# A change to a kernel

A Trainium2 kernel in raw Bass. Each change is traced through the code before it is run; then its result is given, and at the end why.

## The inputs

The reference program's inputs, by name, type and shape:

~~~text
L0_attn_x: float32 [8, 1024, 256]
L0_attn_Wq: float32 [256, 256]
L0_attn_bq: float32 [256]
L0_attn_Wk: float32 [256, 256]
L0_attn_bk: float32 [256]
L0_attn_Wv: float32 [256, 256]
L0_attn_bv: float32 [256]
L0_attn_Wp: float32 [256, 256]
L0_attn_bp: float32 [256]
L0_attn_rel_bias_table: float32 [32, 16]
L0_ffn_col_emb: float32 [16, 256]
L0_ffn_gate_w1: float32 [256, 128]
L0_ffn_gate_b1: float32 [128]
L0_ffn_gate_w2: float32 [128, 16]
L0_ffn_gate_b2: float32 [16]
L0_ffn_W_cols: float32 [16, 256, 64]
L0_ffn_b_cols: float32 [16, 64]
L0_ffn_proj_w: float32 [1024, 256]
L0_ffn_proj_b: float32 [256]
L0_ffn_ln_g: float32 [256]
L0_ffn_ln_b: float32 [256]
~~~

## The kernel

This version passes the check below. Parts that the changes do not touch are left out, as marked.

~~~python
from contextlib import ExitStack
import numpy as np
import concourse.bass as bass
from concourse import mybir
from concourse.alu_op_type import AluOpType as ALU
F32 = mybir.dt.float32
BF16 = mybir.dt.bfloat16
ACT = mybir.ActivationFunctionType
AX = mybir.AxisListType
P = 128
B, T, C = 8, 1024, 256
H, D = 16, 16
GH = 4
NG = H // GH
NT = T // P
CT = 2
CH = CT * P
NC = T // CH
KC = C // P
E = 16
N = 64
EM = E * N // P
BUCKETS = 32
LOWEST = -3.0e38
OFF = -1.0e30
STACK = 6 * D
Q_PARTS = (0, 0, 0, 1, 1, 2)
K_PARTS = (0, 1, 2, 0, 1, 0)
LEAD = NG + 1
HALF = 512
EXTRA = E
QKV = 3 * C + EXTRA
STEPS = [
# ... lines 34 to 37 left out
NS = len(STEPS)
SLOTS = NS * GH
BIASED = [0, 1, 2, 6, 7, 8, 9]
LAST_STEP = (2, NS - 1)
RING = 3
PROBS = 4
SETUP = 4
ROW_TILES = [
# ... lines 46 to 53 left out
EARLY, LATE = range(3), range(3, len(ROW_TILES))
ALL_ROWS = [(h, k) for ks in (EARLY, LATE) for h in range(GH) for k in ks]
FIRST_LATE = (0, LATE[0])
MIDDLE, LAST = (3, 5, 6), (4, 7, 8, 9)
FIRST_ROWS = [(h, k) for ks in (EARLY, MIDDLE, LAST) for h in range(GH) for k in ks]
FIRST_MIDDLE, FIRST_LAST = (0, MIDDLE[0]), (0, LAST[0])
SHEARED = 32
PV_AFTER = 8
SPREAD = 4
SHEAR = 3 * P
N_OFF = 512
CHOSEN_STEPS = 8
NORM_STEPS = 5
M_PIECE = 2
C_PIECES = CT * EM // M_PIECE
N_PIECES = 2
BESIDE = {1: [('columns', 3)],
# ... lines 71 to 83 left out
          17: [('hidden', None)],
          19: [('v', 1)],
          21: [('gate', None), ('o_turn', 0)],
          23: [('cast', 0)],
          25: [('left', 0), ('middle', 0)],
          26: [('y_turn', 0)],
          28: [('load_k', None), ('project_begun', 0)],
          29: [('project', 0)],
          30: [('cast', 1)],
          31: [('left', 1)],
          32: [('y_turn', 1)],
          34: [('middle', 1)],
          35: [('project_begun', 1)],
          37: [('project', 1)]}
OPENING = [("columns", 0), ("columns", 1), ("columns", 2)]
NEURONS = [("neurons", (k, m)) for k in range(EM // N_PIECES) for m in range(N_PIECES)]
FIRST = ["stats", "center", "x_turn", "qk_begun 0", "qk 0", "qk_begun 1", "qk 1", "turn 1", "v 0", "v 1",
         "hidden", "gate"]
BETWEEN = ["next center", "cast 0", "left 0", "choose", "cast 1", "left 1", "next x_turn", "middle 0", "later stats", "tie",
           "middle 1", "next qk_begun 0", "next qk 0", "choice", "next qk_begun 1", "next qk 1", "next v 0",
           "next turn 1", "next v 1", "next hidden", "mask_turn", "next gate"]
CLOSING = [("load", None), ("load_v", None), ("neurons", (0, 0)), ("neurons", (0, 1)), ("pv", NS - 1), ("o_out", 1),
           ("neurons", (1, 0)), ("neurons", (1, 1)), ("neurons", (2, 0)), ("shift", None),
           ("stats", None), ("choose", None), ("neurons", (2, 1)), ("neurons", (3, 0)), ("finish", None),
           ("neurons", (3, 1)), ("tie", None), ("o_turn", 1), ("shift_turn", None), ("center", None)]
FRONT = {"x_turn", "qk_begun", "qk", "v", "hidden", "gate", "choose", "tie", "cast", "left", "middle"}
FRONT_AHEAD = {"stats", "center"}
FRONT_BEHIND = {"choice", "mask_turn"}
FFN = {"ffn_in", "skip", "neurons"}
FFN_LATER = {"columns", "y2_stats", "finish", "rest_in"}
BANKED = {"x_turn", "qk", "v", "gate", "mask_turn", "o_turn", "shift_turn",
          "columns", "y_turn", "project"}
PE_TIME = {"score": 2, "pv": 9, "columns": 9, "neurons": 10, "x_turn": 4, "qk": 9, "v": 9, "qk_begun": 9,
           "project_begun": 9, "hidden": 9, "mask_turn": 2, "o_turn": 4, "y_turn": 4,
           "project": 9}
DVE_TIME = {"score": 2, "center": 7, "qk": 7, "v": 5, "gate": 1, "choose": 3, "tie": 4, "choice": 3,
            "y2_stats": 10, "mask_turn": 3, "left": 6, "o_turn": 6, "project": 6, "finish": 7, "stats": 10}
def with_rows(plan, first, last, rows):
    spare, most = [], 0
    for at, (stage, arg) in enumerate(plan):
        if first <= at < last:
            dve = 8 if (stage, arg) == ("columns", C_PIECES - 1) else DVE_TIME.get(stage, 0)
            most += PE_TIME.get(stage, 0) - dve + (SPREAD if stage == "score" else 0)
        spare.append(most)
    whole, placed, out = max(spare[first:last]), 0, []
    for at, p in enumerate(plan):
        if at == first:
            out += [("row", row) for row in rows[:2]]
            placed = 2
        if at == last:
            out += [("row", row) for row in rows[placed:]]
            placed = len(rows)
        out.append(p)
        while first <= at < last and placed < len(rows) * spare[at] // whole:
            out.append(("row", rows[placed]))
            placed += 1
    return out
NEEDS = {"qk_begun": "x_turn", "qk": "x_turn", "v": "x_turn", "hidden": "x_turn",
         "project_begun": "y_turn", "project": "y_turn",
         "y_turn": "o_turn", "y2_stats": "columns"}
class Order:
    def __init__(self):
        self.stages, self.banks, self.rings, self.used = [], 0, 0, {}
    def add(self, stage, g, arg=None):
        needs = self.used.get(NEEDS.get(stage))
        if stage == "turn":
            needs = self.used["qk", arg]
        if stage == "gate":
            needs = self.used["hidden"]
        if stage == "pv":
            needs = self.used["score", arg]
        self.stages.append((stage, g, arg, self.banks, self.rings, needs))
        ringed = stage in ("score", "neurons", "hidden")
        self.used[stage] = self.rings if ringed else self.banks
        self.used[stage, arg[0] if stage == "score" else arg] = self.used[stage]
        self.banks += stage in BANKED and not (stage == "columns" and arg < C_PIECES - 1)
        self.rings += ringed and not (stage == "neurons" and arg[1] < N_PIECES - 1)
def iteration(batch):
    o = Order()
    for g in range(NG):
        has_front = batch + (g + LEAD) // NC < B
        has_ffn = batch + (g + 2) // NC < B
        has_later = batch + (g + 1) // NC < B
        has_next = not (batch == B - 1 and g == NG - 1)
        has_load = batch < B - 1 or g + 2 < NG
        plan = list(OPENING)
        for i in range(SLOTS):
            s, h = divmod(i, GH)
            plan.append(("score", (s, h)))
            if i >= PV_AFTER and (i - PV_AFTER) % GH == 0:
                done = (i - PV_AFTER) // GH
                plan.append(("pv", done))
                if done == LAST_STEP[0]:
                    plan.append(("o_out", 0))
            plan += [(stage, arg + 2 * (g == 0) if stage in ("y_turn", "project_begun", "project") else arg)
                     for stage, arg in BESIDE.get(i, [])]
        plan += [("pv", s) for s in range((SLOTS - 1 - PV_AFTER) // GH + 1, NS - 1)]
        plan += CLOSING
        def here(stage):
            return (has_front if stage in FRONT
                    else batch + (g + LEAD + 1) // NC < B if stage in FRONT_AHEAD
                    else batch + (g + LEAD - 1) // NC < B if stage in FRONT_BEHIND else has_ffn if stage in FFN else has_later if stage in FFN_LATER
                    else has_next if stage in ("widen", "shift", "shift_turn")
                    else has_load if stage in ("load_q", "load_k", "load", "load_v")
                    else (g == NG - 1 or (g == 0 and batch > 0)) if stage in ("y_turn", "project_begun", "project")
                    else True)
        plan = [(stage, arg) for stage, arg in plan if here(stage)]
        if has_next:
            plan = with_rows(plan, 0, plan.index(("shift", None)), ALL_ROWS)
        for stage, arg in plan:
            o.add(stage, g + (stage in FRONT_AHEAD) - (stage in FRONT_BEHIND), arg)
    if batch == B - 1:
        for k in range(NC // 2, NC):
            o.add("y_turn", NG - 1, k)
            o.add("project_begun", NG - 1, k)
            o.add("project", NG - 1, k)
    return o
def prologue():
    o = Order()
    def add(stage, g):
        stage, *arg = stage.removeprefix("next ").removeprefix("later ").split()
        o.add(stage, g, int(arg[0]) if arg else None)
    def between(g, beside):
        for stage in BETWEEN:
            at = g + {"next": 1, "later": 2}.get(stage.split()[0], 0)
            if at < 0:
                add(stage, at)
            for stage, at, arg in beside.get(stage, []):
                o.add(stage, at, arg)
    def spread(stages, rows):
        done = 0
        for at, (stage, g, arg) in enumerate(stages):
            o.add(stage, g, arg)
            upto = len(rows) * (at + 1) // len(stages)
            for row in rows[done:upto]:
                o.add("row", -1, row)
            done = upto
    def each(g, text):
        return [(stage, g, int(arg[0]) if arg else None) for stage, *arg in map(str.split, text.split(", "))]
    for stage in FIRST:
        add(stage, -LEAD)
        if stage == "x_turn":
            o.add("stats", -4)
    between(-5, {"next gate": [("skip", -2, None)]})
    between(-4, {"next v 1": [("load_q", -2, None), ("load_k", -2, None)]})
    between(-3, {"next v 1": [("load_part", -2, 2)]})
    early, last = GH * len(EARLY), GH * len(LAST)
    rows = FIRST_ROWS[:early], FIRST_ROWS[early:-last], FIRST_ROWS[-last:]
    neurons = [[(stage, g, arg) for stage, arg in NEURONS] for g in (-2, -1)]
    columns = [("columns", -1, k) for k in range(C_PIECES)]
    spread(each(-2, "cast 0, left 0, middle 0, cast 1, left 1, middle 1") + [("load_part", -2, 3)], [])
    spread(neurons[0] + each(-1, "center"), rows[0])
    spread(each(-2, "choose, load_v") + each(-1, "x_turn, qk_begun 0, qk 0") + each(-2, "tie")
           + each(-1, "qk_begun 1, qk 1") + each(-2, "choice") + each(-1, "v 0, v 1, load_q, load_k, rest_in")
           + each(-2, "mask_turn") + each(-1, "hidden, gate"), rows[1])
    spread(columns + each(-1, "choose, cast 0, left 0, middle 0, y2_stats, ffn_in, cast 1, left 1, middle 1, tie, "
                          "load, skip, widen, load_v") + [("stats", 0, None)] + neurons[1][:4], rows[2])
    spread([("shift", -1, None)] + neurons[1][4:] + each(-1, "finish, shift_turn") + [("center", 0, None)], [])
    return o
def layer_kernel(nc, a, out):
    ctx = ExitStack()
    with ctx:
        def sb(name, shape, dt=F32):
            return ctx.enter_context(nc.sbuf_tensor(name, shape, dt))
        def pb(name, shape, dt=F32):
            return ctx.enter_context(nc.psum_tensor(name, shape, dt))
        def sem(name):
            return ctx.enter_context(nc.semaphore(name))
        kept_d = nc.dram_tensor("kept_d", (B, NC, P, 2, CT * C), F32, kind="Internal").ap()
        parts_d = nc.dram_tensor("parts_d", (B, 3, 2 * KC, P, T), BF16, kind="Internal").ap()
        v_d = nc.dram_tensor("v_d", (B, P, NT, C), F32, kind="Internal").ap()
        rest_d = nc.dram_tensor("rest_d", (B, P, NT, C), F32, kind="Internal").ap()
        offsets_d = nc.dram_tensor("offsets_d", (2, H, N_OFF), F32, kind="Internal").ap()
        turns_d = nc.dram_tensor("turns_d", (NC, P, 2, CH), F32, kind="Internal").ap()
        sheared_d = nc.dram_tensor("sheared_d", (2, H, SHEARED, SHEAR), F32, kind="Internal").ap()
        ident = sb("ident", [P, P])
# ... lines 260 to 281 left out
        stats = sb("stats", [P, CT, 6])
# ... lines 283 to 291 left out
        def normed(g):
            return (skip, ffn_t) if g == -LEAD else (xn, xn_t)
        rest = sb("rest", [P, CT, C])
        qk = sb("qk", [P, 2, KC, CH])
# ... lines 296 to 300 left out
        gate_in = sb("gate_in", [P, CT, E])
        gate_th = sb("gate_th", [P, CT, E])
        logits = sb("logits", [P, CT, E])
        top = sb("top", [P, CT])
        tied = sb("tied", [P, CT, E])
        ranked = sb("ranked", [P, CT, E])
        first = sb("first", [P, CT])
        others = sb("others", [P, CT, E])
# ... lines 309 to 333 left out
        o_sb = sb("o_sb", [P, HALF])
        inv = sb("inv", [P, 4, GH])
        y = sb("y", [P, NT, C])
        y_t = sb("y_t", [P, KC, CH])
# ... lines 338 to 341 left out
        bank_pair = [pb(f"bank{i}", [P, 512]) for i in range(2)]
# ... lines 343 to 353 left out
        cast = sem("cast")
        offsets_made = sem("offsets_made")
        offsets_out = sem("offsets_out")
# ... lines 357 to 359 left out
        bank_filled = [sem(f"bank_filled{i}") for i in range(2)]
        bank_drained = [sem(f"bank_drained{i}") for i in range(2)]
# ... lines 362 to 387 left out
        lo_ready = sem("lo_ready")
# ... lines 389 to 392 left out
        chosen = sem("chosen")
# ... lines 394 to 410 left out
        o_out = sem("o_out")
        inv_ready = sem("inv_ready")
        rest_in_done = [sem(f"rest_in{i}") for i in range(2)]
        result_out = [sem(f"result_out{i}") for i in range(2)]
        parts_of_run = [(prologue(), -1)] + [(iteration(b), b) for b in range(B)]
        def run(engine, body):
            banks, rings = 0, 0
            for order, b in parts_of_run:
                body(order.stages, b, (banks // 2 + SETUP, banks % 2), (rings, rings % RING))
                banks += order.banks
                rings += order.rings
        def bank_use(bank_n, use):
            return (use + bank_n[1]) % 2, bank_n[0] + (use + bank_n[1]) // 2
        def projected(b, g):
            return b if g == NG - 1 else b - 1
        def chunk_of(b, g):
            n = g + LEAD
            if isinstance(b, int) and b < 0:
                return n // NC, n % NC, n
            fb, c = b + n // NC, n % NC
            return fb, c, fb * NC + c
        def ffn_of(b, g, ahead):
            m = g + ahead
            if isinstance(b, int) and b < 0:
                return m // NC, m % NC, m
            fb, c = b + m // NC, m % NC
            return fb, c, fb * NC + c
        def next_group(b, g):
            ab, ag = (0, 0) if g < 0 else (b, g + 1) if g + 1 < NG else (b + 1, 0)
            return ab, ag, ab * NG + ag
        def loaded_group(b, g):
            tb, tg = (0, g + 2) if g < 0 else (b, g + 2) if g + 2 < NG else (b + 1, g + 2 - NG)
            return tb, tg, tb * NG + tg
        def wait(eng, s, value):
            if not isinstance(value, int) or value > 0:
                eng.wait_ge(s, value)
        def alone(eng):
            eng.sem_inc(counted, 1)
        def ropes(n, r):
            return n if n < NC else NC + 2 * (n - NC) + r
        def rotated(eng, n, r):
            if r == 1 and n < NC:
                eng.wait_ge(turn_step, n * 3 + 3)
            else:
                eng.wait_ge(rot_ready, ropes(n, r) + 1)
        def by_sin(n, r):
            return [(rot[:, r, s, :], qk[:, r, 1 - s, :], turns[:, n % 2, 1, :], ALU.mult) for s in range(KC)]
        def by_cos(n, r):
            cos = turns[:, n % 2, 0, :].rearrange("p (o t) -> p o t", o=1).to_broadcast((P, KC, CH))
            return qk[:, r], qk[:, r], cos, ALU.mult
        def added(r):
            return [(rot[:, r, s, :], qk[:, r, s, :], rot[:, r, s, :], op) for s, op in enumerate((ALU.subtract, ALU.add))]
        def sort_weights(eng, r):
            for k in range(KC):
                eng.tensor_copy(w_qkv[:, k, r * C:(r + 1) * C].rearrange("p (s e h) -> p s e h", s=2, h=H),
                                w_raw[:, r, k, :].rearrange("p (h s e) -> p s e h", s=2, h=H)).then_inc(sorted_ready[r], 1)
        block = ctx.enter_context(nc.Block())
        @block.sync
        def _(sp):
            def every(ap1d, n):
                return bass.AP(ap1d.tensor, 0, [[0, P], [1, n]])
            x_v = a["x"].rearrange("b (c t p) f -> b c p t f", c=NC, p=P)
            out_v = out.rearrange("b (c t p) f -> b c p t f", c=NC, p=P)
            def load_x(fb, c):
                wait(sp, xn_ready, fb * NC + c - 1)
                alone(sp)
                sp.dma_start(x[:, c % 2], x_v[fb, c]).then_inc(x_in[c % 2], 16)
# ... lines 478 to 509 left out
            def load_turns(n):
                sp.dma_start(turns[:, n % 2], turns_d[n % NC]).then_inc(turns_in[n % 2], 16)
            for i in range(2):
                sp.wait_ge(bank_drained[i], 4)
            sp.dma_start(turns_d.rearrange("c p k n -> p c (k n)"), tables).then_inc(turns_out, 16)
            sp.wait_ge(turns_out, 16)
# ... lines 516 to 518 left out
            sp.dma_start(offsets_d.rearrange("r h n -> h r n"),
                         y[0:H, 0:4, :].rearrange("h (r a) c -> h r (a c)", r=2)).then_inc(offsets_out, 16)
            sp.wait_ge(offsets_out, 16)
            for r in (1, 0):
                sp.dma_start(sheared_d[r], bass.AP(offsets_d.tensor, r * (H * N_OFF + P),
                                                   [[N_OFF, H], [0, SHEARED], [1, SHEAR]])).then_inc(sheared, 16)
            def load_late(first, last):
                with nc.allow_non_contiguous_dma(reason="one bias per partition, once"):
                    for dst, src in late_weights[first:last]:
                        sp.dma_start(dst, src).then_inc(columns_in, 16)
            def load_near(r, near, first, last, landed):
                for p in range(0, P, SHEARED):
                    sp.dma_start(near[p:p + SHEARED, first:last, :],
                                 bass.AP(sheared_d.tensor, (r * H + first) * SHEARED * SHEAR + P - r - p,
                                         [[SHEAR - 1, SHEARED], [SHEARED * SHEAR, last - first], [1, 2 * P]])) \
                        .then_inc(landed, 16)
            def part_of(tb, i, at, tg, times):
                return bass.AP(parts_d.tensor, (((tb * 3 + i) * 2 * KC + at) * P + tg * GH) * T + times.start,
                               [[H * T, D], [T, GH], [1, times.stop - times.start]])
            def load_half(tb, tg, part, of, at, stack, landed):
                times = slice(part * HALF, (part + 1) * HALF)
                for r in range(2 * 3):
                    src = part_of(tb, of[r], at, tg, times)
                    sp.dma_start(stack[tg % 2][r * D:(r + 1) * D, :, times], src).then_inc(landed[tg % 2], 16)
            def body(stages, b, bank_n, ring_n):
                for stage, g, arg, banks, rings, needs in stages:
# ... lines 545 to 637 left out
                    elif stage == "shift_turn":
                        sp.wait_ge(bank_drained[i], use + 2)
                        for r in range(3):
                            sp.dma_start(stack_q[ag % 2][STACK + r:STACK + r + 1].rearrange("r h (q t) -> r (h q) t", t=P),
                                         shift_t[r * GH * NT:(r + 1) * GH * NT, :]).then_inc(shift_in, 16)
                    elif stage == "y_turn" and arg == 0:
                        sp.wait_ge(rest_out, (b + 1) * (NC * 16))
# ... lines 645 to 669 left out
        def _(pool):
# ... lines 671 to 686 left out
            def body(stages, b, bank_n, ring_n):
                for stage, g, arg, banks, rings, needs in stages:
# ... lines 689 to 756 left out
                    elif stage == "rest_in":
# ... lines 758 to 789 left out
        def _(act):
# ... lines 791 to 796 left out
            act.dma_start(act_t[0:E, 0, :], a["col_emb"]).then_inc(setup_in, 16)
            act.dma_start(ident[:, :], a["ident"]).then_inc(setup_in, 16)
            act.dma_start(rotary, a["rotary"]).then_inc(setup_in, 16)
            act.dma_start(act_t[0:E, 1:5, :].rearrange("p m n -> p (m n)"), a["pick"]).then_inc(setup_in, 16)
            act.wait_ge(setup_in, SETUP_LOADS * 16)
            for r in range(2):
                act.wait_ge(bank_filled[r], 1)
                act.activation(y[0:H, 2 * r:2 * r + 2, :].rearrange("h a c -> h (a c)"), bank_pair[r][0:H, :],
                               ACT.Copy).then_inc(offsets_made, 1)
                act.wait_ge(offsets_made, r + 1)
                act.sem_inc(bank_drained[r], 1)
            for j in range(NC):
                act.wait_ge(bank_filled[j % 2], 2 + j // 2)
                act.activation(tables[:, j, :], bank_pair[j % 2][:, :], ACT.Copy).then_inc(bank_drained[j % 2], 1)
            act.wait_ge(bank_filled[0], SETUP)
            act.activation(w_qkv[:, :, 3 * C:QKV], bank_pair[0][:, 0:KC * E].rearrange("p (k e) -> p k e", e=E),
                           ACT.Copy).then_inc(cast, 1)
# ... lines 814 to 819 left out
            def body(stages, b, bank_n, ring_n):
                for stage, g, arg, banks, rings, needs in stages:
# ... lines 822 to 826 left out
                    if stage == "score":
# ... lines 828 to 836 left out
                        act.activation(probs[:, (g * NS + s) % PROBS, h, 0:width],
                                       ring[(rings + ring_n[1]) % RING][:, 0:width], ACT.Exp,
                                       scale=float(D) ** -0.5).then_inc(ring_drained, 1)
                    elif stage == "o_out":
                        k = b * (2 * NG) + (2 * g + arg)
                        act.wait_ge(probs_used, b * (NG * NS) + (g * NS + LAST_STEP[arg] + 1 + PROBS))
                        act.wait_ge(inv_ready, k + 1)
                        act.activation(o_sb[:, :], o_bank[:, :], ACT.Copy).then_inc(o_out, 1)
                    elif stage == "x_turn":
                        act.wait_ge(bank_filled[i], use + 1)
                        wait(act, kept_out, (n - 1) * 16)
                        for t in range(CT):
                            ins = act.activation(normed(g)[1][:, :, t * P:(t + 1) * P],
# ... lines 850 to 858 left out
                    elif stage == "gate":
                        act.wait_ge(bank_drained[i], use + 2)
                        act.activation(gate_th[:, :, :], gate_in[:, :, :], ACT.Tanh, scale=0.5) \
                            .then_inc(tanh_ready, 1)
                    elif stage == "choice":
                        act.wait_ge(chosen, n * CHOSEN_STEPS + 4)
                        act.activation(shares[:, :, :], below[:, :, :], ACT.Exp).then_inc(share_ready, 1)
                    elif stage == "cast":
                        rotated(act, n, arg)
                        wait(act, parts_out[0], n * 16)
                        act.activation(parts[0][:, KC * arg:KC * arg + KC, :], rot[:, arg], ACT.Copy).then_inc(hi_ready, 1)
                    elif stage == "middle":
# ... lines 871 to 891 left out
                    elif stage == "y_turn":
                        act.wait_ge(bank_filled[i], use + 1)
                        for t in range(CT):
                            ins = act.activation(y_t[:, :, t * P:(t + 1) * P],
                                                 bank[:, t * C:(t + 1) * C].rearrange("p (k n) -> p k n", n=P),
                                                 ACT.Copy)
                        ins.then_inc(bank_drained[i], 1)
            run(act, body)
        @block.tensor
        def _(pe):
            pe.wait_ge(setup_in, SETUP_LOADS * 16)
            pe.wait_ge(filled, 1)
            for r in range(2):
                pe.wait_ge(bank_drained[r], 1)
                pe.matmul(bank_pair[r][0:H, :], y2[0:BUCKETS + 1, 0, 0:H], qk[0:BUCKETS + 1, r, :],
                          start=True, stop=True).then_inc(bank_filled[r], 1)
# ... lines 908 to 925 left out
            def body(stages, b, bank_n, ring_n):
                for stage, g, arg, banks, rings, needs in stages:
# ... lines 928 to 932 left out
                    G = b * NG + g
# ... lines 934 to 1050 left out
                    elif stage == "columns":
# ... lines 1052 to 1057 left out
                        if arg == C_PIECES - 1:
                            ins.then_inc(bank_filled[i], 1)
                    elif stage == "o_turn":
                        pe.wait_ge(o_out, b * (2 * NG) + (2 * g + arg + 2))
                        for q in range(4):
                            ins = pe.transpose(bank[:, q * P:(q + 1) * P], o_sb[:, q * P:(q + 1) * P], ident[:, :])
                        ins.then_inc(bank_filled[i], 1)
                    elif stage == "y_turn":
                        for t in range(CT):
                            for k in range(KC):
                                ins = pe.transpose(bank[:, (t * KC + k) * P:(t * KC + k + 1) * P],
                                                   y[:, arg * CT + t, k * P:(k + 1) * P], ident[:, :])
                        ins.then_inc(bank_filled[i], 1)
                    elif stage in ("project_begun", "project"):
                        for t in ((0,) if stage == "project_begun" else (1,)):
                            for k in range(KC):
                                ins = pe.matmul(bank[:, t * C:(t + 1) * C], y_t[:, k, t * P:(t + 1) * P],
                                                w_out[:, k, :], start=(k == 0), stop=(k == KC - 1))
                        if stage == "project":
                            ins.then_inc(bank_filled[i], 1)
            run(pe, body)
        @block.vector
        def _(dve):
            dve.sem_inc(rows_drained, 2)
            dve.sem_inc(inv_ready, 1)
# ... lines 1083 to 1085 left out
            dve.tensor_copy(angles.rearrange("p (t k h) -> p t k h", t=NT, h=H),
                            rotary[:, :, 0:2, :].rearrange("p t k (e o) -> p t (k e) o", o=1)
                            .to_broadcast((P, NT, D, H))).then_inc(angles_ready, 1)
            emb = act_t[0:E, 0, :]
            dve.tensor_tensor_reduce(y2n[0:E, 0, :], emb, emb, 1.0, 0.0, ALU.mult, ALU.add,
# ... lines 1091 to 1101 left out
            def each(col):
                return col.rearrange("p (t o) -> p t o", o=1).to_broadcast((P, CT, E))
            def body(stages, b, bank_n, ring_n):
                for stage, g, arg, banks, rings, needs in stages:
# ... lines 1106 to 1169 left out
                    elif stage == "o_turn":
                        k = b * (2 * NG) + (2 * g + arg)
                        o4 = bank[:, :].rearrange("p (i h e) -> p i h e", h=GH, e=32)
                        dve.wait_ge(bank_filled[i], use + 1)
                        dve.reciprocal(inv[:, :, :], o4[:, :, :, D]).then_inc(inv_ready, 1)
                        dve.wait_ge(inv_ready, k + 2)
                        dst = y[:, arg * 4:(arg + 1) * 4, g * GH * D:(g + 1) * GH * D]
                        dve.tensor_tensor(dst.rearrange("p i (h d) -> p i h d", d=D), o4[:, :, :, 0:D],
                                          inv[:, :, :].rearrange("p i (h o) -> p i h o", o=1)
                                          .to_broadcast((P, 4, GH, D)), ALU.mult).then_inc(bank_drained[i], 1)
# ... lines 1180 to 1231 left out
                    elif stage == "gate":
                        dve.wait_ge(bank_filled[i], use + 1)
                        dve.tensor_tensor(gate_in[:, :, :], bank[:, 0:CT * E].rearrange("p (t e) -> p t e", e=E),
                                          b_gate[:, :].rearrange("p (o e) -> p o e", o=1)
                                          .to_broadcast((P, CT, E)), ALU.add).then_inc(bank_drained[i], 1)
                    elif stage == "choose":
                        step = lambda k: dve.wait_ge(chosen, n * CHOSEN_STEPS + k)
                        dve.wait_ge(tanh_ready, n + 1)
                        dve.scalar_tensor_tensor(out=logits[:, :, :], in0=gate_th[:, :, :], scalar=0.5,
                                                 in1=like[:, :, :], op0=ALU.mult, op1=ALU.add).then_inc(chosen, 1)
                        step(1)
                        dve.tensor_reduce(top[:, :], logits[:, :, :], AX.X, ALU.max).then_inc(chosen, 1)
                    elif stage == "tie":
                        step = lambda k: dve.wait_ge(chosen, n * CHOSEN_STEPS + k)
                        step(2)
                        dve.tensor_tensor(tied[:, :, :], logits[:, :, :], each(top[:, :]), ALU.is_equal) \
                            .then_inc(chosen, 1)
                        dve.tensor_tensor(below[:, :, :], logits[:, :, :], each(top[:, :]), ALU.subtract) \
                            .then_inc(chosen, 1)
                        step(3)
                        dve.tensor_tensor(ranked[:, :, :], tied[:, :, :],
                                          rank[:, :].rearrange("p (o e) -> p o e", o=1).to_broadcast((P, CT, E)),
                                          ALU.mult).then_inc(chosen, 1)
                    elif stage == "choice":
                        step = lambda k: dve.wait_ge(chosen, n * CHOSEN_STEPS + k)
                        step(5)
                        dve.tensor_reduce(first[:, :], ranked[:, :, :], AX.X, ALU.max).then_inc(chosen, 1)
                        step(6)
                        dve.tensor_tensor(others[:, :, :], ranked[:, :, :], each(first[:, :]), ALU.not_equal) \
                            .then_inc(chosen, 1)
                    elif stage == "mask_turn":
                        dve.wait_ge(share_ready, n + 1)
                        dve.tensor_reduce(total[:, :], shares[:, :, :], AX.X, ALU.add).then_inc(chosen, 1)
                        dve.wait_ge(chosen, n * CHOSEN_STEPS + 8)
                        dve.reciprocal(weight[:, c, :], total[:, :]).then_inc(weight_ready, 1)
                    elif stage == "left":
                        dve.wait_ge(hi_ready, n * KC + (arg + 1))
# ... lines 1269 to 1306 left out
SETUP_LOADS = 6
QK_LOADS = 6
LOADS = 11
LATE_LOADS = KC + 3
NEAR_LOADS = 3 * P // SHEARED
FILLS = 5
PADS = 4
_INS = {
# ... lines 1315 to 1346 left out
def kernel(**inputs):
# ... lines 1348 to 1352 left out
    for name, arr in list(given.items()) + list(shape_constants().items()):
        arrays[f"in_{name}_dram"] = arr
        args[name] = nc.dram_tensor(f"in_{name}_dram", arr.shape, mybir.dt.from_np(arr.dtype),
                                    kind="ExternalInput").ap()
    out = nc.dram_tensor("out_0_dram", (B, T, C), F32, kind="ExternalOutput").ap()
# ... lines 1358 to 1361 left out
~~~

## The check

Each version is built for the chip and then run in the instruction-level simulator with its race detector on. The run must end, and the outputs must be finite and agree with the reference within bounds. A version can fail by a data race, a semaphore race, a deadlock, NaN or inf, wrong values, a read of memory that it has not written, or a refusal by the build. The simulator fills memory that was never written with NaN and refuses most reads of bytes that still belong to an earlier tile.

## Change 1, to the kernel above

~~~diff
--- before.py
+++ after.py
@@ -81,20 +81,22 @@
           12: [('load_q', None), ('v', 0)],
           15: [('qk_begun', 1)],
           16: [('qk', 1)],
-          17: [('hidden', None)],
+          17: [('hidden', None), ('o_move', 0)],
           19: [('v', 1)],
-          21: [('gate', None), ('o_turn', 0)],
-          23: [('cast', 0)],
+          21: [('gate', None)],
+          22: [('o_recip', 0)],
+          23: [('o_store', 0), ('cast', 0)],
           25: [('left', 0), ('middle', 0)],
-          26: [('y_turn', 0)],
-          28: [('load_k', None), ('project_begun', 0)],
-          29: [('project', 0)],
-          30: [('cast', 1)],
+          26: [('o_fetch', 0), ('rest_back', 0)],
+          28: [('load_k', None)],
+          30: [('cast', 1), ('o_scale', 0)],
           31: [('left', 1)],
-          32: [('y_turn', 1)],
-          34: [('middle', 1)],
-          35: [('project_begun', 1)],
-          37: [('project', 1)]}
+          33: [('project_begun', 0)],
+          34: [('middle', 1), ('project', 0)],
+          36: [('project_begun', 1)],
+          38: [('project', 1)]}
+for _at, _stage in ((2, "o_recip"), (3, "o_store"), (6, "o_fetch"), (10, "o_scale")):
+    BESIDE[_at] = BESIDE[_at] + [(_stage, 1)]
 OPENING = [("columns", 0), ("columns", 1), ("columns", 2)]
 NEURONS = [("neurons", (k, m)) for k in range(EM // N_PIECES) for m in range(N_PIECES)]
 FIRST = ["stats", "center", "x_turn", "qk_begun 0", "qk 0", "qk_begun 1", "qk 1", "turn 1", "v 0", "v 1",
@@ -102,22 +104,21 @@
 BETWEEN = ["next center", "cast 0", "left 0", "choose", "cast 1", "left 1", "next x_turn", "middle 0", "later stats", "tie",
            "middle 1", "next qk_begun 0", "next qk 0", "choice", "next qk_begun 1", "next qk 1", "next v 0",
            "next turn 1", "next v 1", "next hidden", "mask_turn", "next gate"]
-CLOSING = [("load", None), ("load_v", None), ("neurons", (0, 0)), ("neurons", (0, 1)), ("pv", NS - 1), ("o_out", 1),
+CLOSING = [("load", None), ("load_v", None), ("neurons", (0, 0)), ("neurons", (0, 1)), ("pv", NS - 1), ("o_out", 1), ("o_move", 1),
            ("neurons", (1, 0)), ("neurons", (1, 1)), ("neurons", (2, 0)), ("shift", None),
            ("stats", None), ("choose", None), ("neurons", (2, 1)), ("neurons", (3, 0)), ("finish", None),
-           ("neurons", (3, 1)), ("tie", None), ("o_turn", 1), ("shift_turn", None), ("center", None)]
+           ("neurons", (3, 1)), ("tie", None), ("shift_turn", None), ("center", None)]
 FRONT = {"x_turn", "qk_begun", "qk", "v", "hidden", "gate", "choose", "tie", "cast", "left", "middle"}
 FRONT_AHEAD = {"stats", "center"}
 FRONT_BEHIND = {"choice", "mask_turn"}
 FFN = {"ffn_in", "skip", "neurons"}
 FFN_LATER = {"columns", "y2_stats", "finish", "rest_in"}
-BANKED = {"x_turn", "qk", "v", "gate", "mask_turn", "o_turn", "shift_turn",
-          "columns", "y_turn", "project"}
+BANKED = {"x_turn", "qk", "v", "gate", "mask_turn", "shift_turn", "columns", "project"}
 PE_TIME = {"score": 2, "pv": 9, "columns": 9, "neurons": 10, "x_turn": 4, "qk": 9, "v": 9, "qk_begun": 9,
-           "project_begun": 9, "hidden": 9, "mask_turn": 2, "o_turn": 4, "y_turn": 4,
+           "project_begun": 9, "hidden": 9, "mask_turn": 2,
            "project": 9}
 DVE_TIME = {"score": 2, "center": 7, "qk": 7, "v": 5, "gate": 1, "choose": 3, "tie": 4, "choice": 3,
-            "y2_stats": 10, "mask_turn": 3, "left": 6, "o_turn": 6, "project": 6, "finish": 7, "stats": 10}
+            "y2_stats": 10, "mask_turn": 3, "left": 6, "o_recip": 3, "project": 6, "finish": 7, "stats": 10}
 def with_rows(plan, first, last, rows):
     spare, most = [], 0
     for at, (stage, arg) in enumerate(plan):
@@ -139,8 +140,7 @@
             placed += 1
     return out
 NEEDS = {"qk_begun": "x_turn", "qk": "x_turn", "v": "x_turn", "hidden": "x_turn",
-         "project_begun": "y_turn", "project": "y_turn",
-         "y_turn": "o_turn", "y2_stats": "columns"}
+         "y2_stats": "columns"}
 class Order:
     def __init__(self):
         self.stages, self.banks, self.rings, self.used = [], 0, 0, {}
@@ -175,26 +175,31 @@
                 plan.append(("pv", done))
                 if done == LAST_STEP[0]:
                     plan.append(("o_out", 0))
-            plan += [(stage, arg + 2 * (g == 0) if stage in ("y_turn", "project_begun", "project") else arg)
+            plan += [(stage, arg + 2 * (g == 0) if stage in ("project_begun", "project") else arg)
                      for stage, arg in BESIDE.get(i, [])]
         plan += [("pv", s) for s in range((SLOTS - 1 - PV_AFTER) // GH + 1, NS - 1)]
         plan += CLOSING
-        def here(stage):
-            return (has_front if stage in FRONT
+        def behind(stage, arg):
+            return stage in ("o_recip", "o_store", "o_fetch", "o_scale") and arg == 1
+        def here(stage, arg):
+            return (batch + g > 0 if behind(stage, arg)
+                    else g == NG - 1 if stage == "rest_back"
+                    else has_front if stage in FRONT
                     else batch + (g + LEAD + 1) // NC < B if stage in FRONT_AHEAD
                     else batch + (g + LEAD - 1) // NC < B if stage in FRONT_BEHIND else has_ffn if stage in FFN else has_later if stage in FFN_LATER
                     else has_next if stage in ("widen", "shift", "shift_turn")
                     else has_load if stage in ("load_q", "load_k", "load", "load_v")
-                    else (g == NG - 1 or (g == 0 and batch > 0)) if stage in ("y_turn", "project_begun", "project")
+                    else (g == NG - 1 or (g == 0 and batch > 0)) if stage in ("project_begun", "project")
                     else True)
-        plan = [(stage, arg) for stage, arg in plan if here(stage)]
+        plan = [(stage, arg) for stage, arg in plan if here(stage, arg)]
         if has_next:
             plan = with_rows(plan, 0, plan.index(("shift", None)), ALL_ROWS)
         for stage, arg in plan:
-            o.add(stage, g + (stage in FRONT_AHEAD) - (stage in FRONT_BEHIND), arg)
+            o.add(stage, g + (stage in FRONT_AHEAD) - (stage in FRONT_BEHIND) - behind(stage, arg), arg)
     if batch == B - 1:
+        for stage in ("o_recip", "o_store", "o_fetch", "o_scale"):
+            o.add(stage, NG - 1, 1)
         for k in range(NC // 2, NC):
-            o.add("y_turn", NG - 1, k)
             o.add("project_begun", NG - 1, k)
             o.add("project", NG - 1, k)
     return o
@@ -253,6 +258,7 @@
         parts_d = nc.dram_tensor("parts_d", (B, 3, 2 * KC, P, T), BF16, kind="Internal").ap()
         v_d = nc.dram_tensor("v_d", (B, P, NT, C), F32, kind="Internal").ap()
         rest_d = nc.dram_tensor("rest_d", (B, P, NT, C), F32, kind="Internal").ap()
+        inv_d = nc.dram_tensor("inv_d", (2, GH, HALF), F32, kind="Internal").ap()
         offsets_d = nc.dram_tensor("offsets_d", (2, H, N_OFF), F32, kind="Internal").ap()
         turns_d = nc.dram_tensor("turns_d", (NC, P, 2, CH), F32, kind="Internal").ap()
         sheared_d = nc.dram_tensor("sheared_d", (2, H, SHEARED, SHEAR), F32, kind="Internal").ap()
@@ -332,9 +338,10 @@
         tables = probs[:, 2, :, :]
         angles = probs[:, 3, :, :].rearrange("p a n -> p (a n)")
         o_sb = sb("o_sb", [P, HALF])
-        inv = sb("inv", [P, 4, GH])
-        y = sb("y", [P, NT, C])
-        y_t = sb("y_t", [P, KC, CH])
+        sums = sb("sums", [P, D])
+        inv = sb("inv", [P, D])
+        inv_b = sb("inv_b", [P, HALF])
+        y_t = sb("y_t", [P, KC, T])
         result = sb("result", [P, 2, CT, C])
         ring = [pb(f"scores{i}", [P, HALF]) for i in range(RING)]
         row_ring = [pb(f"rows{i}", [P, 512]) for i in range(2)]
@@ -409,7 +416,12 @@
         shift_in = sem("shift_in")
         probs_used = sem("probs_used")
         o_out = sem("o_out")
+        y_in = sem("y_in")
+        sums_in = sem("sums_in")
         inv_ready = sem("inv_ready")
+        inv_out = sem("inv_out")
+        inv_in = sem("inv_in")
+        y_ready = sem("y_ready")
         rest_in_done = [sem(f"rest_in{i}") for i in range(2)]
         result_out = [sem(f"result_out{i}") for i in range(2)]
         parts_of_run = [(prologue(), -1)] + [(iteration(b), b) for b in range(B)]
@@ -435,6 +447,9 @@
                 return m // NC, m % NC, m
             fb, c = b + m // NC, m % NC
             return fb, c, fb * NC + c
+        def value_half(b, g, half):
+            rows = slice((g % 2) * GH * D, (g % 2 + 1) * GH * D)
+            return b * (2 * NG) + (2 * g + half), rows, y_t[rows, g % NG // 2, half * HALF:(half + 1) * HALF]
         def next_group(b, g):
             ab, ag = (0, 0) if g < 0 else (b, g + 1) if g + 1 < NG else (b + 1, 0)
             return ab, ag, ab * NG + ag
@@ -517,7 +532,7 @@
             load_turns(1)
             sp.wait_ge(offsets_made, 2)
             sp.dma_start(offsets_d.rearrange("r h n -> h r n"),
-                         y[0:H, 0:4, :].rearrange("h (r a) c -> h r (a c)", r=2)).then_inc(offsets_out, 16)
+                         y_t[0:H, 0, :].rearrange("h (r n) -> h r n", r=2)).then_inc(offsets_out, 16)
             sp.wait_ge(offsets_out, 16)
             for r in (1, 0):
                 sp.dma_start(sheared_d[r], bass.AP(offsets_d.tensor, r * (H * N_OFF + P),
@@ -640,7 +655,28 @@
                         for r in range(3):
                             sp.dma_start(stack_q[ag % 2][STACK + r:STACK + r + 1].rearrange("r h (q t) -> r (h q) t", t=P),
                                          shift_t[r * GH * NT:(r + 1) * GH * NT, :]).then_inc(shift_in, 16)
-                    elif stage == "y_turn" and arg == 0:
+                    elif stage == "o_move":
+                        k, rows, dst = value_half(b, g, arg)
+                        sp.wait_ge(o_out, k + 2)
+                        wait(sp, inv_ready, k)
+                        for h in range(GH):
+                            sp.dma_start(sums[32 * h:32 * h + 32, :],
+                                         o_sb[32 * h + D:32 * h + D + 1, :].rearrange("o (n e) -> o n e", e=D)) \
+                                .then_inc(sums_in, 16)
+                        for h in range(GH):
+                            sp.dma_start(dst[h * D:(h + 1) * D], o_sb[32 * h:32 * h + D, :]).then_inc(y_in, 16)
+                    elif stage == "o_store":
+                        k, rows, dst = value_half(b, g, arg)
+                        sp.wait_ge(inv_ready, k + 1)
+                        wait(sp, y_ready, k - 1)
+                        sp.dma_start(inv_d[k % 2].rearrange("h (n e) -> (h n) e", e=D), inv[:, :]).then_inc(inv_out, 16)
+                    elif stage == "o_fetch":
+                        k, rows, dst = value_half(b, g, arg)
+                        sp.wait_ge(inv_out, (k + 1) * 16)
+                        wait(sp, y_ready, k)
+                        sp.dma_start(inv_b[rows, :], bass.AP(inv_d.tensor, (k % 2) * GH * HALF,
+                                                             [[HALF, GH], [0, D], [1, HALF]])).then_inc(inv_in, 16)
+                    elif stage == "rest_back":
                         sp.wait_ge(rest_out, (b + 1) * (NC * 16))
                         for k in range(2):
                             sp.wait_ge(result_out[k], b * (NC // 2 * 16) + 16)
@@ -754,6 +790,11 @@
                         for operands in added(arg):
                             ins = pool.tensor_tensor(*operands)
                         ins.then_inc(rot_ready, 1)
+                    elif stage == "o_scale":
+                        k, rows, dst = value_half(b, g, arg)
+                        pool.wait_ge(inv_in, (k + 1) * 16)
+                        pool.wait_ge(y_in, (k + 1) * GH * 16)
+                        pool.tensor_tensor(dst, dst, inv_b[rows, :], ALU.mult).then_inc(y_ready, 1)
                     elif stage == "rest_in":
                         mb, mc, m = ffn_of(b, g, 1)
                         pool.wait_ge(x_again, (m + 1) * 16)
@@ -801,7 +842,7 @@
             act.wait_ge(setup_in, SETUP_LOADS * 16)
             for r in range(2):
                 act.wait_ge(bank_filled[r], 1)
-                act.activation(y[0:H, 2 * r:2 * r + 2, :].rearrange("h a c -> h (a c)"), bank_pair[r][0:H, :],
+                act.activation(y_t[0:H, 0, r * N_OFF:(r + 1) * N_OFF], bank_pair[r][0:H, :],
                                ACT.Copy).then_inc(offsets_made, 1)
                 act.wait_ge(offsets_made, r + 1)
                 act.sem_inc(bank_drained[r], 1)
@@ -840,7 +881,8 @@
                     elif stage == "o_out":
                         k = b * (2 * NG) + (2 * g + arg)
                         act.wait_ge(probs_used, b * (NG * NS) + (g * NS + LAST_STEP[arg] + 1 + PROBS))
-                        act.wait_ge(inv_ready, k + 1)
+                        wait(act, y_in, k * GH * 16)
+                        wait(act, sums_in, k * GH * 16)
                         act.activation(o_sb[:, :], o_bank[:, :], ACT.Copy).then_inc(o_out, 1)
                     elif stage == "x_turn":
                         act.wait_ge(bank_filled[i], use + 1)
@@ -889,13 +931,6 @@
                             ins = act.activation(act_t[:, mm, :], ring[(rings + ring_n[1]) % RING][:, m * CH:(m + 1) * CH],
                                                  ACT.Gelu, bias=b_cols[:, mm:mm + 1])
                         ins.then_inc(ring_drained, 1)
-                    elif stage == "y_turn":
-                        act.wait_ge(bank_filled[i], use + 1)
-                        for t in range(CT):
-                            ins = act.activation(y_t[:, :, t * P:(t + 1) * P],
-                                                 bank[:, t * C:(t + 1) * C].rearrange("p (k n) -> p k n", n=P),
-                                                 ACT.Copy)
-                        ins.then_inc(bank_drained[i], 1)
             run(act, body)
         @block.tensor
         def _(pe):
@@ -1057,21 +1092,12 @@
                                             w_proj[:, m, :], start=(m == 0), stop=(m == EM - 1))
                         if arg == C_PIECES - 1:
                             ins.then_inc(bank_filled[i], 1)
-                    elif stage == "o_turn":
-                        pe.wait_ge(o_out, b * (2 * NG) + (2 * g + arg + 2))
-                        for q in range(4):
-                            ins = pe.transpose(bank[:, q * P:(q + 1) * P], o_sb[:, q * P:(q + 1) * P], ident[:, :])
-                        ins.then_inc(bank_filled[i], 1)
-                    elif stage == "y_turn":
-                        for t in range(CT):
-                            for k in range(KC):
-                                ins = pe.transpose(bank[:, (t * KC + k) * P:(t * KC + k + 1) * P],
-                                                   y[:, arg * CT + t, k * P:(k + 1) * P], ident[:, :])
-                        ins.then_inc(bank_filled[i], 1)
                     elif stage in ("project_begun", "project"):
+                        pe.wait_ge(y_ready, projected(b, g) * (2 * NG) + (2 * NG - 1 + arg // 2))
                         for t in ((0,) if stage == "project_begun" else (1,)):
                             for k in range(KC):
-                                ins = pe.matmul(bank[:, t * C:(t + 1) * C], y_t[:, k, t * P:(t + 1) * P],
+                                at = arg * CH + t * P
+                                ins = pe.matmul(bank[:, t * C:(t + 1) * C], y_t[:, k, at:at + P],
                                                 w_out[:, k, :], start=(k == 0), stop=(k == KC - 1))
                         if stage == "project":
                             ins.then_inc(bank_filled[i], 1)
@@ -1079,7 +1105,6 @@
         @block.vector
         def _(dve):
             dve.sem_inc(rows_drained, 2)
-            dve.sem_inc(inv_ready, 1)
             for i in range(2):
                 dve.memset(v_aug[i][:, :, :, :], 0.0).then_inc(padded, 1)
             dve.wait_ge(setup_in, SETUP_LOADS * 16)
@@ -1167,16 +1192,11 @@
                             .then_inc(shift_step, 1)
                         step(5)
                         dve.tensor_copy(shift_p[:, 2, :], shift_l[:, 1, :]).then_inc(shift_step, 1)
-                    elif stage == "o_turn":
-                        k = b * (2 * NG) + (2 * g + arg)
-                        o4 = bank[:, :].rearrange("p (i h e) -> p i h e", h=GH, e=32)
-                        dve.wait_ge(bank_filled[i], use + 1)
-                        dve.reciprocal(inv[:, :, :], o4[:, :, :, D]).then_inc(inv_ready, 1)
-                        dve.wait_ge(inv_ready, k + 2)
-                        dst = y[:, arg * 4:(arg + 1) * 4, g * GH * D:(g + 1) * GH * D]
-                        dve.tensor_tensor(dst.rearrange("p i (h d) -> p i h d", d=D), o4[:, :, :, 0:D],
-                                          inv[:, :, :].rearrange("p i (h o) -> p i h o", o=1)
-                                          .to_broadcast((P, 4, GH, D)), ALU.mult).then_inc(bank_drained[i], 1)
+                    elif stage == "o_recip":
+                        k = value_half(b, g, arg)[0]
+                        dve.wait_ge(sums_in, (k + 1) * GH * 16)
+                        wait(dve, inv_out, k * 16)
+                        dve.reciprocal(inv[:, :], sums[:, :]).then_inc(inv_ready, 1)
                     elif stage == "stats":
                         dve.wait_ge(x_in[c % 2], (fb * (NC // 2) + (c // 2 + 1)) * 16)
                         for t in range(CT):
~~~

### Trace

1. Hunks in order.
- BESIDE: o_turn and y_turn go. New are o_move 0 (slot 17), o_recip 0 (22), o_store 0 (23), o_fetch 0 and rest_back (26), o_scale 0 (30). Projections move to 33 to 38. Half 1 gets slots 2, 3, 6, 10.
- CLOSING: o_move 1 follows o_out 1. BANKED, the time tables and NEEDS lose o_turn and y_turn.
- iteration: half-1 stages run in the next group with g−1, plus a tail for the last batch.
- New: inv_d (2,4,512), sums and inv [128,16], inv_b [128,512], y_t [128,2,1024]. y is gone.
- New semaphores: y_in, sums_in, inv_out, inv_in, y_ready. New helper value_half.
- Setup offsets are staged in y_t.
- SP gets o_move, o_store, o_fetch, rest_back; Pool gets o_scale; DVE gets o_recip and loses its `inv_ready` pre-increment.
- ACT o_out waits on y_in and sums_in. PE loses both transposes and waits on y_ready.

2. Indices. `BIASED` reaches 9 and `LAST_STEP = (2, NS - 1)`, so NS is taken as 10 and SLOTS as 40. pv 2 lands at slot 16, so o_out 0 precedes o_move 0 at slot 17. k = 8b+2g+half. For a behind stage in group 0 of batch b, g = −1: k = 8b−1, rows use −1 % 2 = 1 (partitions 64 to 127), plane −1 % 4 // 2 = 1. These equal the values for (b−1, g=3, half 1). `batch + g > 0` drops the stage only for b=0, g=0, and the tail supplies k=63. Each k from 0 to 63 gets every stage once.

3. Layout. The old o4 view has 32 rows per head, values in 0:16 and the sum in row 16. o_move copies rows 32h..32h+15 to channel 64(g%2)+16h+d of plane g//2, which is channel 64g+16h+d as before. Sum row 32h+16 goes to `sums[32h+n, e]` for time 16n+e. inv_d[h] viewed as "(h n) e" restores time order. The fetch `[[HALF,GH],[0,D],[1,HALF]]` gives 64 rows, each head repeated 16 times; the Trainium skill, "DMA: Bandwidth & Descriptors", allows a repeated source. The mapping is right. The o_sb source keeps one partition in dim 0. dst and `inv_b[rows]` both start at partition 0 or 64 in SBUF, legal for Pool.

4. o_sb. `sp.wait_ge(o_out, k + 2)`: is the count right? The removed PE line used the same value, 8b+2g+arg+2, so o_out has one extra increment made in lines left out. ACT overwrites o_sb for k after `y_in ≥ 64k` and `sums_in ≥ 64k`, meaning all eight DMAs of each earlier half. Move k cannot issue before o_out k, so those counts hold no increments of k. Closed by those two waits.

5. sums and inv. Without the pre-increment, recip k brings inv_ready to k+1. o_move k waits `inv_ready ≥ k`, so recip k−1 has read sums. Recip k waits `sums_in ≥ 64(k+1)`: 64 for k=0, 4096 for k=63. Move k+1 needs inv_ready ≥ k+1, so the count is exact. Recip k waits `inv_out ≥ 16k`, so store k−1 has read inv; store k waits `inv_ready ≥ k+1`. Both directions are ordered.

6. inv_d and inv_b. Store k reuses the slot of k−2 and waits `y_ready ≥ k−1`: scale k−2 is done, which followed fetch k−2. Fetch k waits `inv_out ≥ 16(k+1)`; store k+1 comes later on SP, so no stray increments. Fetch k waits `y_ready ≥ k`, so every earlier scale has read inv_b. Scale k waits `inv_in ≥ 16(k+1)`; fetch k+1 needs y_ready ≥ k+1, which keeps that exact.

7. y_in at o_scale. Can move k+1 fill `y_in ≥ 64(k+1)` before move k lands? Move k+1 needs o_out k+1, and ACT issues that only after `y_in ≥ 64(k+1)`, when only moves up to k exist. The threshold is therefore met by one set of increments.

8. PE read of y_t. arg 0 and 1 wait `y_ready ≥ 8b+7`, scale of k=8b+6 (g=3, half 0, slot 30, before slot 33). arg 2 and 3 wait 8b+8, scale of k=8b+7 (slot 10 of the next group 0, or the tail). Chunks 0, 1 span times 0 to 511, and chunks 2, 3 span 512 to 1023. Every increment of y_ready comes from Pool, and fetch k+1 waits for scale k, so the counts cover all groups.

9. Overwrite of y_t in the next batch. Does anything order PE's reads of batch b before o_move of batch b+1? Half 0 is projected in group 3, slots 33 to 38. Move (b+1, g=0, half 0) follows o_out 0, which waits on `probs_used` for pv 2, later in PE program order. Half 1 is projected in group 0, slots 33 to 38; move (b+1, 0, half 1) follows o_out 1 after pv 9 in CLOSING. The Trainium skill, "TensorE: Matmul & The Clock Gate", states that matmuls start and end in program order. y_t is the stationary operand, loaded before its matmul ends. Move (b+1, 0, half 0) at slot 17 writes columns 0:512, disjoint from the pending half-1 reads. The PE pv lines are left out. Setup staging in y_t[0:16,0,:] is read by a DMA that `sp.wait_ge(offsets_out, 16)` completes before any move.

10. Removed blocks. The old ACT wait `inv_ready ≥ k+1` is replaced as in step 4; o_out still drains o_bank. With y_turn out of BANKED, project_begun takes the bank number of the next banked stage. Between slots 33 and 34 and between 36 and 38, BESIDE lists only middle, which is not banked, so begun and project share one bank. project_begun is not in BANKED, and its `needs` becomes None. Who holds it back until that bank's previous drain? The PE header is left out. qk_begun has the same shape and a `needs` on x_turn, which is not always the use two back in its own bank, so `needs` does not look like the bank guard. No printed line shows a conflict. rest_back sits at slot 26 of g=3, where y_turn 0 stood, before the first project.

11. Deadlock. SP order per group: store 1 (slot 3), fetch 1 (6), move 0 (17), store 0 (23), fetch 0 (26), move 1. Each wait points to an earlier slot: recip at 2 or 22, scale at 30 or 10. ACT o_out k waits for the move just after o_out k−1. The tail runs recip, store, fetch, scale, then project. No cycle forms.

12. Space. Removed per partition: y 8192 B, y_t 2048 B, inv 64 B. Added: y_t 8192, inv_b 2048, sums 64, inv 64. Net growth is 64 B. Five semaphores are added.

13. No fault follows from the printed lines. The riskiest new access is o_move overwriting y_t that PE read for the previous batch, closed by `sp.wait_ge(o_out, k + 2)` through the `probs_used` wait. The residual risks are the bank guard for project_begun in unseen lines and a builder refusal of the reshaping DMAs. The version is expected to pass.

Verdict before the run: it passes the check (chance of passing: 66 in 100).

### Result

The version failed with a data race.

~~~text
RaceCondition: Serialization hazard (Pool instruction with Q7 core 4 reading SBUF partitions 64-79 then Pool instruction with Q7 core 0 reading SBUF partitions 64-79): the earlier instruction is Pool instruction #151 and engine Pool is only synchronized with Pool instructions through #148 when the current instruction issues; two Q7 cores both reading, or both writing, the same 16 SBUF partitions at the same time can corrupt data and hang the Pool engine (seen on trn2 hardware). Make the Pool engine wait for the earlier instruction's completion before it issues the current one.
Earlier instruction:
I-4142 :  PL TensorTensor wait:S[parts_out2]>=96 out=[dt.bfloat16@part2_set:[[1024, 128], [1, 512]]] in=[dt.float32@qk_set:[[1024, 128], [1, 512]], dt.bfloat16@part1_set:[[1024, 128], [1, 512]]] op=AluOpType.subtract  update:S[lo_ready]++1
Current instruction:
I-4145 :  PL TensorTensor wait:S[y_in]>=192 out=[dt.float32@y_t_set+131072:[[2048, 64], [1, 512]]] in=[dt.float32@y_t_set+131072:[[2048, 64], [1, 512]], dt.float32@inv_b_set+32768:[[512, 64], [1, 512]]] op=AluOpType.mult  update:S[y_ready]++1
~~~

## Trying a fix

Pool instruction #151 is the new `o_scale`: `y_in`>=192 is (k + 1) * GH * 16 with k = 2, so batch 0, group 1, half 0, whose rows are 64 to 127; offset 131072 is 64 * 2048. Its Q7 cores count from partition 64, so core 0 reads 64-79. The earlier instruction, which updates `lo_ready`, starts at partition 0 over 128 partitions, so there core 4 reads 64-79. Pool is known finished only through #148, before #151. The waits on `inv_in` and `y_in` cover DMAs, not the earlier instruction. `pool.tensor_tensor(dst, dst, inv_b[rows, :], ...)` set it off; step 3 called that start legal and missed the cores. Pool could wait before and after every odd-group scale, among neighbours partly left out, or the scale could leave Pool. The Vector engine has no such core split and needs neither wait. No other printed Pool line has this start.

~~~diff
--- before.py
+++ after.py
@@ -791,9 +791,4 @@
                             ins = pool.tensor_tensor(*operands)
                         ins.then_inc(rot_ready, 1)
-                    elif stage == "o_scale":
-                        k, rows, dst = value_half(b, g, arg)
-                        pool.wait_ge(inv_in, (k + 1) * 16)
-                        pool.wait_ge(y_in, (k + 1) * GH * 16)
-                        pool.tensor_tensor(dst, dst, inv_b[rows, :], ALU.mult).then_inc(y_ready, 1)
                     elif stage == "rest_in":
                         mb, mc, m = ffn_of(b, g, 1)
@@ -1198,4 +1193,9 @@
                         wait(dve, inv_out, k * 16)
                         dve.reciprocal(inv[:, :], sums[:, :]).then_inc(inv_ready, 1)
+                    elif stage == "o_scale":
+                        k, rows, dst = value_half(b, g, arg)
+                        dve.wait_ge(inv_in, (k + 1) * 16)
+                        dve.wait_ge(y_in, (k + 1) * GH * 16)
+                        dve.tensor_tensor(dst, dst, inv_b[rows, :], ALU.mult).then_inc(y_ready, 1)
                     elif stage == "stats":
                         dve.wait_ge(x_in[c % 2], (fb * (NC // 2) + (c // 2 + 1)) * 16)
~~~

Pool no longer issues an instruction starting at partition 64 here, so both the reported pair and the pair with the next Pool instruction vanish. The counts of `y_ready` stay, still from one engine. Both inputs start in one quadrant. The Vector engine now waits for `o_fetch`, which lies at earlier slots, so no cycle is expected. Space is unchanged. The main risk is a second fault, never reached in the first run, such as the bank guard of `project_begun`. Chance of passing: 77 in 100.

The patched version passed the check.

One sentence above the patch is wrong: in the message, Pool instruction #151 is the earlier instruction, I-4142, and `o_scale` is the current one, I-4145, so Pool was known finished only through #148 when `o_scale` issued. The run confirms that the reported hazard is gone and that the bank guard of `project_begun` did not fail the check; the patched version was not run on a chip. The patch cures the fault by taking the scale off Pool. It gives up the change's placement of that multiply, which returns to the Vector engine, where `o_turn` had it. Scaling both row halves on Pool in one instruction from partition 0 is another place to mend.

## Why change 1 failed

The deciding rule comes from the message: two Q7 cores must not both read, or both write, the same 16 partitions at once, even in different tensors, and queue order on Pool does not keep them apart. Before the change the multiply by `inv` ran on the Vector engine, in `o_turn`. The scales of group 0 start at partition 0, so each core keeps its own partitions there.

This kernel was not run on a chip. The message reports corruption and hangs on trn2.

The trace in hindsight. Step 3 closed too early: "dst and `inv_b[rows]` both start at partition 0 or 64 in SBUF, legal for Pool." The build did accept the operands, but the step assumed that a legal start partition needs no ordering against earlier Pool work. Steps 6 and 7 checked o_scale only against DMAs; no step looked at its neighbours on the Pool queue.

The printed code showed the ingredients. `value_half` gives `rows` starting at 64 for odd g, o_scale waits on two DMA semaphores only, and Pool also runs other tensor operations, such as `added(arg)`. The exact partner, I-4142, lies in lines left out.

The counts in steps 2, 5 and 8 recount correctly, and the patched version keeps them. Step 13 ranked the o_move overwrite of `y_t` as the riskiest access; the patched version leaves o_move as it was and passes. The step's expectation of a pass was false: it carried over step 3's "legal for Pool", and its residual risks leave out the order of o_scale against earlier Pool work.

To carry over. When a change adds a Pool compute instruction whose start partition differs from that of its neighbours on the Pool queue, check whether different cores then read, or write, the same 16 partitions. Where they do, the later instruction must be ordered after the completion of the earlier one, both before and after the new instruction; waits on DMA semaphores alone did not satisfy the race detector here.
